# A change to a kernel

A Trainium2 kernel in Tile. Each change is traced through the code before it is run; then its result is given, and at the end why.

## The inputs

The reference program's inputs, by name, type and shape:

~~~text
x: float32 [6250, 256]
src: int32 [100000]
dst: int32 [100000]
edge_weight: float32 [100000]
L0_gnn_W0: float32 [256, 256]
L0_gnn_b0: float32 [256]
L0_gnn_g0: float32 [256]
L0_gnn_beta0: float32 [256]
L0_gnn_W1: float32 [256, 256]
L0_gnn_b1: float32 [256]
L0_gnn_g1: float32 [256]
L0_gnn_beta1: float32 [256]
L0_ffn_Wr: float32 [256, 8]
L0_ffn_br: float32 [8]
L0_ffn_ln_g: float32 [8, 256]
L0_ffn_ln_b: float32 [8, 256]
L0_ffn_W1: float32 [8, 256, 1024]
L0_ffn_b1: float32 [8, 1024]
L0_ffn_W2: float32 [8, 1024, 256]
L0_ffn_b2: float32 [8, 256]
L1_gnn_W_self: float32 [256, 256]
L1_gnn_b_self: float32 [256]
L1_gnn_W_msg: float32 [256, 256]
L1_gnn_b_msg: float32 [256]
L1_gnn_ln_gamma: float32 [256]
L1_gnn_ln_beta: float32 [256]
L1_ffn_attention_mask: float32 [8, 1, 1, 512]
L1_ffn_wr: float32 [256, 1]
L1_ffn_br: float32 [1]
L1_ffn_w1: float32 [256, 1024]
L1_ffn_b1: float32 [1024]
L1_ffn_w2: float32 [1024, 256]
L1_ffn_b2: float32 [256]
~~~

## The kernel

This version passes the check below. Parts that the changes do not touch are left out, as marked.

~~~python
from contextlib import ExitStack
import concourse.bass as bass
import concourse.tile as tile
from concourse import mybir
F32 = mybir.dt.float32
F16 = mybir.dt.float16
I32 = mybir.dt.int32
AF = mybir.ActivationFunctionType
OP = mybir.AluOpType
AX = mybir.AxisListType
PSUM = bass.MemoryType.PSUM
SYNC = mybir.DependencyInfo(mybir.DependencyClass.Sync, mybir.DependencyReason.DATA)
N = 6250
D = 256
E = 100000
P = 128
NB = 49
NPAD = NB * P
SB = 256
NI = 25
R = 18
NR = (E + R - 1) // R
JG = 7
NJG = NB // JG
IC = NI * R
SX = 16.0
SW = 64.0
EPS = 1e-5
FAR = 16384
NE = 8
HID = 1024
TB = 256
REG = NPAD + TB
NBLK = 56
ROW = 2 * D + 8
NPERM = NE * REG + TB
WC1 = 2 * 2 * HID + 24
WCOL = WC1 + 8 * 2 * D + D
C2 = (E + P - 1) // P
KK = N // 2 - 1
LEAD = 7
HOTJ = 5
REST = 42
ATB = 5
PARTS = [0], [1, 2], [3, 4, 5, 6]
PRE = -60
# ... lines 47 to 53 stand in the diff
def bc(ap, shape):
    return ap.to_broadcast(shape)
def bc_rows(ap, n):
    return bass.AP(tensor=ap.tensor, offset=ap.offset, ap=[[0, n], [1, ap.shape[1]]])
class K:
    def __init__(self, ctx, tc, A):
        self.ctx, self.tc, self.nc, self.A = ctx, tc, tc.nc, A
        self.ed, self.lin, self.rows = {}, {}, {}
    def pool(self, name, bufs=1, psum=False):
        if psum:
            return self.tc.tile_pool(name=name, bufs=bufs, space=PSUM)
        return self.tc.tile_pool(name=name, bufs=bufs)
    def consts(self):
        nc = self.nc
        cp = self.cp
        def iota(name, shape, pattern, base, cm, dt):
            f = cp.tile(shape, F32, name=name + "f")
            nc.gpsimd.iota(f, pattern=pattern, base=base, channel_multiplier=cm,
                           allow_small_or_imprecise_dtypes=True)
            if dt == F32:
                return f
            h = cp.tile(shape, F16, name=name)
            nc.vector.tensor_copy(h, f)
            return h
        self.pidx = iota("pidx", [P, 1], [[0, 1]], 0, 1, F32)
        jp = iota("jp", [P, P], [[1, P]], 0, -1, F32)
        self.jblk = iota("jblk", [P, NB], [[1, NB]], 0, 0, F32)
        self.iotaB = iota("iotaB", [P, NBLK], [[1, NBLK]], 0, 0, F32)
        self.identf = cp.tile([P, P], F32, name="identf")
        nc.vector.tensor_scalar(self.identf, jp, 0.0, None, op0=OP.is_equal)
        self.ident = cp.tile([P, P], F16, name="ident")
# ... lines 85 to 95 left out
    def rsqrt(self, out, var, n, eps, scale=1.0):
        nc = self.nc
        t = self.wk.tile([P, n], F32, name=f"rs{n}")
        s2 = 1.0 / (scale * scale)
        nc.vector.tensor_scalar(t, var, s2, eps * s2, op0=OP.mult, op1=OP.add)
        nc.gpsimd.tensor_tensor(out, t, self.mhalf[:, :n], op=OP.pow)
    def norm0(self, g, pool, low):
# ... lines 103 to 107 left out
        st = pool.tile([P, JG, 6], F32, name="st0")
        mv = pool.tile([P, JG, 2], F32, name="mv0")
        for c in range(JG):
            nc.vector.bn_stats(st[:, c, :], xb[:, c, :])
            yield 3
        for c in range(JG):
            nc.vector.bn_aggr(mv[:, c, :], st[:, c, :])
        yield 2
        t = pool.tile([P, JG], F32, name="t0")
        s2 = 1.0 / (SX * SX)
        nc.vector.tensor_scalar(t, mv[:, :, 1], s2, EPS * s2, op0=OP.mult, op1=OP.add)
        rs = pool.tile([P, JG], F32, name="rs0")
        yield 2
        nc.gpsimd.tensor_tensor(rs, t, self.mhalf[:, :JG], op=OP.pow)
        yield 6
        nm = pool.tile([P, JG], F32, name="nm0")
        nc.vector.scalar_tensor_tensor(nm, mv[:, :, 0], -1.0, rs, op0=OP.mult, op1=OP.mult)
        yield 2
        xf = pool.tile([P, JG, D], F32, name="xf", bufs=1)
        for c in range(JG):
            j = g * JG + c
            ap = dict(bias=nm[:, c:c + 1], scale=rs[:, c:c + 1])
            nc.scalar.activation(xf[:, c, :], xb[:, c, :], AF.Identity, **ap)
            nc.scalar.activation(self.x0hl[:, j, 0:D], xb[:, c, :], AF.Identity, **ap)
# ... lines 132 to 134 left out
    def windows(self, pool):
        nc, A = self.nc, self.A
        NH = A["heads"].shape[1]
        hi = pool.tile([P, NH], I32, name="hi")
        nc.sync.dma_start(hi, A["heads"])
        yield
        hb = pool.tile([P, NH], I32, name="hb")
        nc.vector.tensor_scalar(hb, hi, 7, None, op0=OP.arith_shift_right)
        for gs in PARTS:
# ... lines 144 to 155 left out
            idx = pool.tile([P, n], I32, name=f"idx{n}")
# ... lines 157 to 179 left out
    def edges(self, g, pool, late):
# ... lines 181 to 183 left out
        ti = pool.tile([P, JG, R], I32, name="ti")
        tj = pool.tile([P, JG, R], I32, name="tj")
# ... lines 186 to 260 left out
    def split(self, out_hi, out_lo, src, scale, tmp):
        nc = self.nc
        nc.vector.tensor_scalar(out_hi, src, scale, None, op0=OP.mult)
        nc.vector.scalar_tensor_tensor(out_lo, src, scale, out_hi, op0=OP.mult, op1=OP.subtract)
    def lin_weights(self, pool, tmp, name, scale):
# ... lines 266 to 272 left out
        self.split(h[:, :, 0, :], h[:, :, 1, :], f, scale, tmp)
    def row2(self, pool, tmp, names, scale):
# ... lines 275 to 286 left out
        self.split(hi, lo, f, scale, tmp)
# ... lines 288 to 298 left out
    def setup(self, big, tw):
# ... lines 300 to 314 left out
        for n in ("w0t", "w1t"):
            yield from self.lin_weights(big, tw, n, SW)
            yield 6
        for n, s in (("b0", SX * SW), ("b1", SX * SW), ("eb2", SW)):
            yield from self.row2(big if n != "eb2" else tw, tw, [n], s)
# ... lines 320 to 324 left out
        nc.vector.tensor_scalar(t[:, :, 10:12], t[:, :, 10:12], SX, None, op0=OP.mult)
# ... lines 326 to 348 left out
    def p4_pools(self, ctx):
        self.pa = ctx.enter_context(self.pool("pa", 2, True))
        self.p4 = ctx.enter_context(self.pool("p4", 1, True))
        self.px = ctx.enter_context(self.pool("px4", 1, True))
        self.pf = ctx.enter_context(self.pool("pf", 2, True))
        self.py = ctx.enter_context(self.pool("py", 1, True))
        self.w4 = ctx.enter_context(self.pool("w4", 1))
# ... lines 356 to 364 left out
    def build(self, i, g, d, s):
# ... lines 366 to 368 left out
        at = self.wa.tile([P, JG, SB], F16, name="at", bufs=ATB)
        for t in range(JG):
# ... lines 371 to 373 left out
            if t % 2 or t == JG - 1:
                nc.scalar.copy(at[:, t - t % 2:t + 1, 0:w], p[:, 0:t % 2 + 1, 0:w])
            if t == JG - 1:
                nc.sync.dma_start(self.AT[i, :, js, 0:w], at[:, :, 0:w])
            yield at
    def apply(self, i, j, first, last, at, xhl, extra, acc):
        nc = self.nc
        for h in range(min(2, NB - 2 * i)):
            w = at[:, j % JG, h * P:(h + 1) * P]
# ... lines 383 to 403 left out
    def linear(self, uT, W, brow):
        nc = self.nc
        ph = self.bank(1, (D,))
        nc.tensor.matmul(ph, self.ones, brow, start=True, stop=False)
        for k in range(2):
            for a, b in ((0, 0), (0, 1), (1, 0)):
                nc.tensor.matmul(ph, uT[:, a, k, :], W[:, k, b, :], start=False, stop=(k == 1 and a == 1))
        return ph
    def stats(self, ph, eps, s=""):
        nc, wp = self.nc, self.wp
        st = wp.tile([P, 6], F32, name="st" + s)
        mv = wp.tile([P, 2], F32, name="mv" + s)
        nc.vector.bn_stats(st, ph)
        nc.vector.bn_aggr(mv, st)
        t = wp.tile([P, 1], F32, name="ve" + s)
        nc.vector.tensor_scalar(t, mv[:, 1:2], eps, None, op0=OP.add)
        return t, mv
    def spread(self, todo, n, gen, slots):
        for k in slots:
            todo.setdefault(n + k, []).append(gen)
    def run_todo(self, todo, n=None):
        for m in (sorted(todo) if n is None else [n]):
            for f in todo.pop(m, []):
# ... lines 427 to 429 left out
    def graph(self, big, ewx):
        nc = self.nc
        todo = {}
# ... lines 433 to 435 left out
        self.Ew = ew.tile([P, NB, 2 * R], I32, name="Ew")
# ... lines 437 to 442 left out
        tiles = [(p, i, j) for p in range(last + 1) for i in range(NI) for j in parts[p]]
# ... lines 444 to 447 left out
        def steps(gen, k=999):
            for _ in range(k):
# ... lines 450 to 459 left out
        for _ in range(10):
# ... lines 461 to 463 left out
        for _ in self.edges(0, pool, False):
            pass
        self.at(todo, PRE + 4, win)
        self.at(todo, PRE + 5, norm)
        for t in range(JG):
            self.at(todo, PRE + 5 * t, self.bucket(0, t, pool, po, pr0, False))
        for p in range(last):
            k, m = len(PARTS[p + 1]), begin[p + 1] - begin[p]
            for q, g in enumerate(PARTS[p + 1]):
                for t in range(JG):
                    n = begin[p] + (m - REST) * (q * JG + t) // (k * JG)
                    if t == 0:
                        self.at(todo, max(n - 20, -20), self.edges(g, pool, True))
                    self.at(todo, n, self.bucket(g, t, pool, po, pr, True))
                self.at(todo, begin[p] + q * (m - 120) // k, self.norm0(g, n0, nc.gpsimd))
        for n in range(PRE, 0):
            self.tick(todo, n)
        pre.close()
        self.at(todo, 5, self.setup(big, bk.enter_context(self.pool("tw"))))
        ats = {}
        def builds():
            todo = [(i, j // JG) for p, i, j in tiles if j % JG == 0]
            hot = [self.hots(*todo.pop(0))]
            for p, i, j in tiles:
                if j % JG == 0:
                    b = self.build(i, j // JG, *hot.pop())
                if j % JG == HOTJ and todo:
                    hot.append(self.hots(*todo.pop(0)))
# ... lines 492 to 494 left out
        for _ in range(LEAD):
            next(b, None)
        for n, (p, i, j) in enumerate(tiles):
# ... lines 498 to 501 left out
            if j == parts[p][0]:
                acc = [self.pu.tile([P, D + 2], F32, name=f"acc{h}") for h in range(2)]
                for h in range(nt(i)):
                    if p < last:
                        self.at(todo, n + len(parts[p]) + 1 + 3 * h, self.partial(2 * i + h, acc[h], p))
                    else:
                        self.spread(todo, n + len(parts[p]) + 14 * h, self.post_a(2 * i + h, acc[h], True), self.SLOTS_A)
            next(b, None)
            self.apply(i, j, j == parts[p][0], j == parts[p][-1], ats[i, j // JG], self.x0hl, 1, acc)
            self.tick(todo, n)
# ... lines 512 to 514 left out
        def load(k):
            if k < NI * NJG:
                i, g = divmod(k, NJG)
                w = min(SB, NPAD - i * SB)
                at = self.wa.tile([P, JG, SB], F16, name="at", bufs=ATB)
                nc.sync.dma_start(at[:, :, 0:w], self.AT[i, :, g * JG:(g + 1) * JG, 0:w])
                ats[i, g] = at
        for k in range(ATB - 1):
            load(k)
        prep = self.prep_experts()
        for k in range(NI * NB):
            n = n0 + k
            i, j = divmod(k, NB)
            if j == 0:
                acc = [self.pu.tile([P, D + 2], F32, name=f"acc{h}") for h in range(2)]
                for h in range(nt(i)):
                    self.spread(todo, n + NB + 24 * h, self.post_b(2 * i + h, acc[h]), self.SLOTS_B)
            if j % JG == 0:
                load(k // JG + ATB - 1)
            self.apply(i, j, j == 0, j == NB - 1, ats[i, j // JG], self.x1hl, 0, acc)
            self.tick(todo, n)
            if k % 14 == 0:
                next(prep, None)
        while todo:
            n += 1
            self.tick(todo, n)
        for _ in prep:
# ... lines 542 to 547 left out
    def post_a(self, blk, acc, part=False):
# ... lines 549 to 551 left out
        if part:
            pa = [wp.tile([P, D + 1], F32, name="xr", bufs=2 * len(PARTS) - 2) for _ in PARTS[1:]]
# ... lines 554 to 573 left out
        ph = self.linear(uT, self.lin["w0t"], self.rows["b0"])
        yield
        t, mv = self.stats(ph, EPS * (SX * SW) ** 2)
        yield
        rs = wp.tile([P, 1], F32, name="rs")
        nc.gpsimd.tensor_tensor(rs, t, self.mhalf[:, :1], op=OP.pow)
        yield
        hn = wp.tile([P, D], F32, name="hn")
        nc.vector.tensor_scalar(hn, ph, mv[:, 0:1], rs, op0=OP.subtract, op1=OP.mult)
        yield
        nc.gpsimd.tensor_mul(hn, hn, self.g0)
        nc.gpsimd.tensor_add(hn, hn, self.be0)
        yield
        hh = wp.tile([P, D], F32, name="h")
        nc.scalar.activation(hh, hn, AF.Silu)
        nc.scalar.activation(self.x1hl[:, blk, 0:D], hh, AF.Copy, scale=SX)
        hs = wp.tile([P, D], F32, name="hs")
        nc.scalar.activation(hs, hh, AF.Copy, scale=SX)
        nc.gpsimd.tensor_sub(self.x1hl[:, blk, D:2 * D], hs, self.x1hl[:, blk, 0:D])
        nc.sync.dma_start(self.H1F[blk * P:(blk + 1) * P, :], hs)
    def post_b(self, blk, acc):
# ... lines 595 to 610 left out
        ph = self.linear(uT, self.lin["w1t"], self.rows["b1"])
        yield
        t, mv = self.stats(ph, EPS * (SX * SW) ** 2)
        yield
        rs = wp.tile([P, 1], F32, name="rs")
        nc.gpsimd.tensor_tensor(rs, t, self.mhalf[:, :1], op=OP.pow)
        yield
        hn = wp.tile([P, D], F32, name="hn")
        nc.vector.tensor_scalar(hn, ph, mv[:, 0:1], rs, op0=OP.subtract, op1=OP.mult)
        yield
        nc.gpsimd.tensor_mul(hn, hn, self.g1)
        nc.gpsimd.tensor_add(hn, hn, self.be1)
        yield
        hh = wp.tile([P, D], F32, name="h")
        nc.scalar.activation(hh, hn, AF.Silu)
# ... lines 626 to 630 left out
        t, mv = self.stats(x1, EPS, "b")
        yield
        rs = wp.tile([P, 1], F32, name="rsb")
        nc.gpsimd.tensor_tensor(rs, t, self.mhalf[:, :1], op=OP.pow)
        yield
        nm = wp.tile([P, 1], F32, name="nm")
        nc.vector.scalar_tensor_tensor(nm, mv[:, 0:1], -1.0, rs, op0=OP.mult, op1=OP.mult)
        xt = wp.tile([P, D], F32, name="xt")
        nc.scalar.activation(xt, x1, AF.Identity, bias=nm, scale=rs)
        yield
        t, mv = self.stats(xt, EPS, "c")
        rs = wp.tile([P, 1], F32, name="rsc")
        nc.gpsimd.tensor_tensor(rs, t, self.mhalf[:, :1], op=OP.pow)
# ... lines 644 to 648 left out
        xT = wp.tile([P, 2, P], F32, name="xT")
        nc.scalar.copy(xT, pX)
        rs2 = wp.tile([P, 1], F32, name="rs2")
        nc.vector.tensor_scalar(rs2, rs, SX, None, op0=OP.mult)
        nm = wp.tile([P, 1], F32, name="nmc")
        nc.vector.scalar_tensor_tensor(nm, mv[:, 0:1], -1.0, rs2, op0=OP.mult, op1=OP.mult)
        xn = wp.tile([P, D], F32, name="xn")
        nc.scalar.activation(xn, xt, AF.Identity, bias=nm, scale=rs2)
        yield
        pr = self.bank(2, (24,))
        for k in range(2):
            nc.tensor.matmul(pr[:, 0:8], xT[:, k, :], self.Wr[:, k, :], start=(k == 0), stop=(k == 1))
# ... lines 661 to 683 left out
        nc.scalar.activation(th, dl, AF.Tanh, scale=0.5)
# ... lines 685 to 691 left out
        pi = wp.tile([P, 2], I32, name="pi", bufs=3)
# ... lines 693 to 698 left out
        for k in range(2):
            nc.gpsimd.memset(self.spacer, 0.0)
            st = nc.gpsimd.indirect_dma_start(
                out=self.PERM, out_offset=bass.IndirectOffsetOnAxis(ap=pi[:, k:k + 1], axis=0),
                in_=rf, in_offset=None)
            if self.scat and k:
                self.tc.declare_no_dep(st.ins, self.scat[-1].ins, reason="rows of another expert")
            if len(self.scat) > 1:
                self.tc.add_manual_dep(st.ins, self.scat[-2].ins.name, SYNC, reason="one scatter at a time may be open")
            self.scat.append(st)
# ... lines 709 to 729 left out
    def block_map(self, pool, ps):
# ... lines 731 to 733 left out
        ri = pool.tile([P, 8], I32, name="rbi")
# ... lines 735 to 740 left out
        ci = pool.tile([P, 8], I32, name="ci")
# ... lines 742 to 769 left out
        self.ebi = self.cp.tile([P, NBLK], I32, name="ebi")
        nc.vector.tensor_copy(self.ebi, self.ebf)
        self.roi = self.cp.tile([P, NBLK], I32, name="roi")
        nc.vector.tensor_copy(self.roi, ro)
    def experts(self):
        nc, tc = self.nc, self.tc
        W, XR, XT, HH, IDX, WT = {}, {}, {}, {}, {}, {}
        def load(b):
            if b >= NBLK:
                return
            e = nc.sync.value_load(self.ebi[0:1, b:b + 1], min_val=0, max_val=NE - 1)
            r = nc.sync.value_load(self.roi[0:1, b:b + 1], min_val=0, max_val=NE * REG)
            XR[b] = self.wx.tile([P, 2, ROW // 2], F32, name="xrw", bufs=4)
            nc.sync.dma_start(XR[b], self.PERM[bass.ds(r, TB), :].rearrange("(m p) c -> p m c", p=P))
            for n, (o, m) in enumerate(((0, WC1), (WC1, WCOL))):
                w = self.wx.tile([P, (m - o) // 2], F32, name=f"wt{n}", bufs=3)
                W[b, n] = w.bitcast(F16)
                nc.sync.dma_start(w, self.WPK[bass.ds(e, 1), :, o // 2:m // 2].rearrange("e p c -> p (e c)"))
        def turn(b):
# ... lines 789 to 798 left out
            XT[b] = self.wx.tile([P, 2, 2, TB], F16, name="xT", bufs=2)
            gb = W[b, 0][:, 4 * HID + 16:WC1].bitcast(F32)
            xe = self.wx.tile([P, 2, TB], F32, name="xe")
            for k in range(2):
                nc.scalar.activation(xe[:, k, :], pT[:, 0, k, :], AF.Identity, bias=gb[:, 2 + k:3 + k],
                                     scale=gb[:, k:k + 1])
# ... lines 805 to 820 left out
            IDX[b] = self.wx.tile([P, 2], I32, name="ti", bufs=3)
            nc.vector.tensor_scalar(IDX[b], z, -1.0, None, op0=OP.add)
        def hidden(b):
            w = W[b, 0]
            bias = w[:, 4 * HID:WC1].bitcast(F32)
            HH[b] = self.wx.tile([P, 2, 8, TB], F16, name="hh", bufs=2)
            for c in range(0, 8, 2):
                ph = self.ph.tile([P, 2, TB], F32, name="ph")
                hf = self.wx.tile([P, 2, TB], F32, name="hf", bufs=3)
                for d in range(2):
                    n = 0
                    for k in range(2):
                        for a, q in ((0, 0), (0, 1), (1, 0)):
                            o = (k * 2 + q) * HID + (c + d) * P
                            nc.tensor.matmul(ph[:, d, :], w[:, o:o + P], XT[b][:, a, k, :], start=(n == 0), stop=(n == 5))
                            n += 1
                for d in range(2):
                    nc.scalar.activation(hf[:, d, :], ph[:, d, :], AF.Gelu, bias=bias[:, c + d:c + d + 1],
                                         scale=1.0 / (SX * SW))
# ... lines 840 to 844 left out
                py = self.py.tile([P, D], F32, name="py")
# ... lines 846 to 856 left out
        load(0)
        load(1)
        turn(0)
        prep = self.prep4()
        for b in range(NBLK + 1):
            if b < NBLK:
                load(b + 2)
# ... lines 864 to 868 left out
        for _ in prep:
            pass
    def prep4(self):
        nc, A, b4, tw = self.nc, self.A, self.b4, self.tw4
        self.srci = b4.tile([P, C2], I32, name="srci")
        nc.sync.dma_start(self.srci, A["src2"])
        yield
        di = tw.tile([P, C2], I32, name="di")
# ... lines 877 to 886 left out
        self.wrv, self.brv = self.vec(b4, "wrv"), self.vec(b4, "brv")
# ... lines 888 to 890 left out
        yield from self.row2(b4, tw, ["bself", "bmsg"], SX * SW)
        yield
        yield from self.row2(b4, tw, ["fb2"], SW)
# ... lines 894 to 915 left out
        yield from self.flag2(tw)
        self.ws = b4.tile([P, NB], F32, name="ws")
        self.mask = b4.tile([P, NB], F32, name="mask")
    def norm2(self):
        nc = self.nc
        self.wk = self.w2
        for g in range(NB // JG):
# ... lines 923 to 925 left out
            st = self.w2.tile([P, JG, 6], F32, name="st2")
            mv = self.w2.tile([P, JG, 2], F32, name="mv2")
            for c in range(JG):
                nc.vector.bn_stats(st[:, c, :], xb[:, c, :])
                nc.vector.bn_aggr(mv[:, c, :], st[:, c, :])
            rs = self.w2.tile([P, JG], F32, name="rs2")
            self.rsqrt(rs, mv[:, :, 1], JG, EPS, SX)
            nm = self.w2.tile([P, JG], F32, name="nm2")
            nc.vector.scalar_tensor_tensor(nm, mv[:, :, 0], -1.0, rs, op0=OP.mult, op1=OP.mult)
            xf = self.w2.tile([P, JG, D], F32, name="xf2", bufs=2)
            for c in range(JG):
                nc.scalar.activation(xf[:, c, :], xb[:, c, :], AF.Identity, bias=nm[:, c:c + 1], scale=rs[:, c:c + 1])
# ... lines 938 to 948 left out
    def flag2(self, pool):
# ... lines 950 to 954 left out
        for c in range(C2):
# ... lines 956 to 960 left out
            else:
                runs.append([c, c + 1, v])
        for n, (a, b, v) in enumerate(runs):
            nc.gpsimd.memset(lo[:, a:b], float(v[0]))
            nc.gpsimd.memset(hi[:, a:b], float(v[1]))
            if n % 8 == 7:
                yield
        yield
        nc.vector.tensor_tensor(lo, self.dstf, lo, op=OP.is_ge)
        yield
        nc.vector.tensor_tensor(hi, self.dstf, hi, op=OP.is_lt)
        yield
        nc.vector.tensor_mul(lo, lo, hi)
        yield
        nc.vector.tensor_scalar(hi, self.dstf, float(FAR), None, op0=OP.is_equal)
        yield
        nc.vector.tensor_add(lo, lo, hi)
        yield
        nc.vector.tensor_mul(hi, self.w8, self.w8)
        yield
        nc.vector.tensor_scalar(hi, hi, (SU * WMAX) ** 2, None, op0=OP.is_lt)
        yield
        nc.vector.tensor_mul(lo, lo, hi)
        yield
        c = pool.tile([P, 1], F32, name="fc2")
        nc.vector.tensor_reduce(c, lo, op=OP.add, axis=AX.X)
        ch = pool.tile([P, 1], F16, name="fh2")
        nc.vector.tensor_copy(ch, c)
        yield
        pf = self.pk.tile([P, 1], F32, name="pc")
        nc.tensor.matmul(pf, self.ones, ch, start=True, stop=True)
        yield
        self.fl2 = self.cp.tile([P, 1], I32, name="fl2")
# ... lines 994 to 1007 stand in the diff
            nc.vector.tensor_mul(s, s, v)
            yield 1
            nc.vector.scalar_tensor_tensor(out, s, 1.5, y, op0=OP.add, op1=OP.mult)
            yield 1
# ... lines 1012 to 1021 stand in the diff
        assert not todo or min(todo) >= n
        for gen in todo.pop(n, []):
# ... lines 1024 to 1033 stand in the diff
            G = {"g": g, "n": n, "done": 0, "b0": sum(self.GS[:g])}
            blocks += [(G, q) for q in range(n)]
        if agg is not None:
            for j, (G, q) in enumerate(blocks):
                if q == 0:
                    gen = self.group(G)
                    next(gen)
                u = self.w4.tile([P, D], F32, name="u4", bufs=2)
                nc.sync.dma_start(u, agg[j * P:(j + 1) * P, 0:D])
                nc.vector.tensor_scalar(u, u, SU, None, op0=OP.mult)
                for _ in self.post2(G, q, u):
                    pass
                if q == G["n"] - 1:
                    for _ in gen:
                        pass
# ... lines 1049 to 1055 stand in the diff
        wr = wctx.enter_context(self.pool("wr"))
        rng = [self.chunk_range(j) for j in range(NB)]
        raw, ring, todo = {}, {}, {}
        nxt = [0, 0]
        def gathers(upto):
            while nxt[0] < min(upto, C2):
                c = nxt[0]
                raw[c] = wr.tile([P, D], F32, name="raw", bufs=RAW)
                nc.gpsimd.indirect_dma_start(out=raw[c], out_offset=None, in_=self.XN2,
                                             in_offset=bass.IndirectOffsetOnAxis(ap=self.srci[:, c:c + 1], axis=0))
                nxt[0] += 1
        def weighted(upto):
            while nxt[1] < min(upto, C2):
                c = nxt[1]
                gathers(c + RAW)
                t, w, f = wr.tile([P, 2, D], F16, name="rows", bufs=RING), self.w8[:, c:c + 1], raw.pop(c)
                nc.scalar.activation(t[:, 0, :], f, AF.Copy, scale=w)
                nc.vector.scalar_tensor_tensor(t[:, 1, :], f, w, t[:, 0, :], op0=OP.mult, op1=OP.subtract)
                ring[c] = t
                nxt[1] += 1
        hot = {}
        def onehots():
            for j in range(NB):
                lo, hi = rng[j]
                dr = self.w4.tile([P, 32], F16, name="dr", bufs=3)
                nc.vector.tensor_scalar(dr[:, 0:hi - lo], self.dstf[:, lo:hi], float(-P * j), None, op0=OP.add)
                for c0 in range(lo, hi, OT):
                    T = min(OT, hi - c0)
                    d = self.w4.tile([P, P, OT], F16, name="d4", bufs=HOTS + 2)
                    nc.vector.tensor_tensor(d[:, :, 0:T], bc(dr[:, None, c0 - lo:c0 - lo + T], [P, P, T]),
                                            self.iotaO[:, :, 0:T], op=OP.is_equal)
                    hot[j, c0] = d
                    yield
        hots = onehots()
        for _ in range(HOTS):
            next(hots)
        n = 0
        weighted(rng[0][1])
        for j, (G, q) in enumerate(blocks):
            if q == 0:
                gen = self.group(G)
                next(gen)
            lo, hi = rng[j]
# ... lines 1099 to 1104 stand in the diff
            for c in range(lo, hi):
                if (c - lo) % OT == 0:
                    next(hots, None)
                    d = hot.pop((j, c))
                weighted(hi + -(-(nhi - hi) * (c - lo + 1) // (hi - lo)))
                for a in range(2):
                    nc.tensor.matmul(pa, d[:, :, (c - lo) % OT], ring[c][:, a, :], start=(c == lo and a == 0),
                                     stop=(c == hi - 1 and a == 1))
# ... lines 1113 to 1122 stand in the diff
    def post2(self, G, q, agg, wait=1):
        nc, w4 = self.nc, self.w4
        j = G["b0"] + q
        xu = w4.tile([P, 2, D], F32, name="xu4", bufs=2)
        nc.sync.dma_start(xu[:, 0, :], self.XN2[j * P:(j + 1) * P, :])
        yield wait
        nc.scalar.copy(xu[:, 1, :], agg)
        yield 3
        yield from self.acquire("px")
        pT = self.px.tile([P, 4, P], F32, name="pT")
# ... lines 1133 to 1149 stand in the diff
        nc.vector.bn_aggr(G["mv"][:, q, :], G["st"][:, q, :])
        G["done"] += 1
# ... lines 1152 to 1181 stand in the diff
                nc.vector.tensor_tensor(hn[:, i], hn[:, i], bc(w[:, None, :], [P, i.stop - i.start, D]), op=op)
                yield 2
        yield 5
# ... lines 1185 to 1192 stand in the diff
        for q in range(n):
            nc.vector.bn_stats(st[:, q, :], x2[:, q, :])
            yield 1 + q % 2
        for q in range(n):
            nc.vector.bn_aggr(mv[:, q, :], st[:, q, :])
        yield 1
# ... lines 1199 to 1227 stand in the diff
        nc.vector.tensor_scalar(nm[:, 0:n], nm[:, 0:n], 1.0 / SX, None, op0=OP.mult)
        yield 6
        for q in range(n):
            nc.scalar.activation(hn[:, q, :], x2[:, q, :], AF.Identity, bias=nm[:, q:q + 1], scale=rs[:, q:q + 1])
            yield 1
        nc.sync.dma_start(self.BASE[b0 * P:(b0 + n) * P, :].rearrange("(c p) f -> p c f", p=P), h)
        self.locks.remove("chain")
        zT = w4.tile([P, 2, 2, 4 * P], F16, name="zT4")
        yield from self.acquire("ffn")
        for q in range(0, n, 2):
            m = min(2, n - q)
            yield from self.acquire("px")
            pT = self.px.tile([P, 4, P], F32, name="pT").rearrange("p a b -> p (a b)").bitcast(F16)
            pT = pT.rearrange("p (a k c) -> p a k c", a=2, k=2)
            for e in range(m):
                for a in range(2):
                    for k in range(2):
                        nc.tensor.transpose(pT[:, a, k, e * P:(e + 1) * P], zh[:, q + e, a, k * P:(k + 1) * P], self.ident)
            yield 2
# ... lines 1247 to 1252 stand in the diff
        for c in range(10):
            if c < 8:
                pf[c] = self.pf.tile([P, 4 * P], F32, name="pf4")
                m = 0
                for k in range(2):
                    for a, b in ((0, 0), (0, 1), (1, 0)):
                        nc.tensor.matmul(pf[c][:, 0:N4], self.F1[:, k, b, c * P:(c + 1) * P], zT[:, a, k, 0:N4],
                                         start=(m == 0), stop=(m == 5))
# ... lines 1261 to 1266 stand in the diff
                hf[c - 1] = w4.tile([P, 4 * P], F32, name="hf4", bufs=2)
                act = dict(bias=self.fb1[:, c - 1:c], scale=1.0 / sc)
                nc.scalar.activation(hf[c - 1][:, 0:N4], pf[c - 1][:, 0:N4], AF.Gelu_apprx_tanh, **act)
                nc.scalar.activation(hh[:, 0, c - 1, 0:N4], pf[c - 1][:, 0:N4], AF.Gelu_apprx_tanh, **act)
            yield self.pace(1)
        yield self.pace(2)
        for q in range(n):
            py = self.py.tile([P, D], F32, name="py4")
            nc.tensor.matmul(py, self.ones, self.rows["fb2"], start=True, stop=False)
            for c in range(8):
                for a, b in ((0, 0), (0, 1), (1, 0)):
                    nc.tensor.matmul(py, hh[:, a, c, q * P:(q + 1) * P], self.F2[:, c, b, :], start=False,
# ... lines 1279 to 1284 stand in the diff
        self.locks.remove("ffn")
        G["y"] = True
    def select(self, pool, psum, ready):
        nc = self.nc
        big = -3.0e38
        shl = pool.tile([P, 8, 15], I32, name="shl")
        i16 = pool.tile([P, 15], I32, name="si16")
        nc.gpsimd.iota(i16, pattern=[[1, 15]], base=1, channel_multiplier=0)
        for r in range(8):
            nc.vector.tensor_scalar(shl[:, r, :], i16, 28 - 4 * r, None, op0=OP.logical_shift_left)
        def to_float(bits, key, n):
            s = pool.tile([P, n], I32, name=f"sb{n}")
            nc.vector.tensor_scalar(s, key, 31, -1, op0=OP.arith_shift_right, op1=OP.bitwise_xor)
            nc.vector.tensor_scalar(s, s, -2 ** 31, None, op0=OP.bitwise_or)
            nc.vector.tensor_tensor(bits, s, key, op=OP.bitwise_xor)
        th0 = pool.tile([P, 15], I32, name="sth0")
        to_float(th0, shl[:, 0, :], 15)
        one = pool.tile([P, NB], F32, name="sone")
        nc.vector.memset(one, 1.0)
        v = pool.tile([P, 1], F32, name="sv")
        nc.vector.tensor_scalar(v, self.pidx, float(N - (NB - 1) * P), None, op0=OP.is_lt)
        nb = pool.tile([P, 1], F32, name="snb")
        nc.vector.tensor_scalar(nb, v, -big, big, op0=OP.mult, op1=OP.add)
        while not ready():
            yield 1
        self.tail = False
        w = pool.tile([P, NB], F32, name="sws")
        nc.vector.tensor_copy(w, self.ws)
        last = w[:, NB - 1:NB]
        nc.vector.tensor_scalar(last, last, v, nb, op0=OP.mult, op1=OP.add)
        kb = pool.tile([P, 1], I32, name="skb")
        full = [P, 15, NB]
        for r in range(8):
# ... lines 1318 to 1320 left out
            else:
                th = pool.tile([P, 15], I32, name="sth")
# ... lines 1323 to 1333 left out
            mi = pool.tile([P, 1], I32, name="smi")
# ... lines 1335 to 1338 left out
            else:
                nc.vector.scalar_tensor_tensor(kb, mi, sh, kb, op0=OP.logical_shift_left, op1=OP.bitwise_xor)
            yield TAIL[1]
        t = kb.bitcast(F32)
        gt = pool.tile([P, NB], F32, name="sgt")
        nc.vector.tensor_scalar(gt, w, t, None, op0=OP.is_gt)
        eq = pool.tile([P, NB], F16, name="seq")
        nc.vector.tensor_scalar(eq, w, t, None, op0=OP.is_equal)
        c1 = pool.tile([P, 1], F32, name="sc1")
        nc.vector.tensor_reduce(c1, gt, op=OP.add, axis=AX.X)
        c2 = pool.tile([P, 1], F16, name="sc2")
        nc.vector.tensor_copy(c2, c1)
        pc = psum()
        nc.tensor.matmul(pc[:, 63:64], self.ones, c2, start=True, stop=True)
        need = pool.tile([P, 1], F32, name="sneed")
        nc.vector.tensor_scalar(need, pc[:, 63:64], -1.0, float(KK), op0=OP.mult, op1=OP.add)
        pe = psum()
        nc.tensor.matmul(pe[:, 0:NB], self.ones, eq, start=True, stop=True)
        inc = pool.tile([P, NB], F32, name="sinc")
        nc.vector.tensor_tensor_scan(inc, one, pe[:, 0:NB], 0.0, OP.mult, OP.add)
        nc.vector.tensor_tensor(inc, inc, pe[:, 0:NB], op=OP.subtract)
        pr = psum()
        nc.tensor.matmul(pr[:, 0:NB], self.stri, eq, start=True, stop=True)
        nc.vector.tensor_tensor(inc, inc, pr[:, 0:NB], op=OP.add)
        ok = pool.tile([P, NB], F32, name="sok2")
        nc.vector.tensor_scalar(ok, inc, need, None, op0=OP.is_lt)
        nc.vector.tensor_mul(ok, ok, eq)
        nc.vector.tensor_add(self.mask, gt, ok)
        self.selected = True
    def finish(self, pool, ready, done):
        nc, out = self.nc, self.A["out"]
# ... lines 1370 to 1389 stand in the diff
                nc.scalar.activation(yw[:, c, :], yw[:, c, :], AF.Copy, scale=m[:, c:c + 1])
            nc.gpsimd.tensor_scalar(yw[:, 3, :], yw[:, 3, :], m[:, 3:4], None, op0=OP.mult)
            nc.gpsimd.tensor_tensor(bs[:, 3, :], yw[:, 3, :], bs[:, 3, :], op=OP.add)
            for c in range(4, JG):
                nc.vector.scalar_tensor_tensor(bs[:, c, :], yw[:, c, :], m[:, c:c + 1], bs[:, c, :], op0=OP.mult, op1=OP.add)
            nc.vector.tensor_tensor(bs[:, 0:3, :], yw[:, 0:3, :], bs[:, 0:3, :], op=OP.add)
            n = min(N - g * JG * P, JG * P)
            q = n // P
            r0 = g * JG * P
# ... lines 1399 to 1405 stand in the diff
            z = q.tile([P, 10, 260], F32, name="z")
            nc.vector.memset(z, 0.0)
            for c in range(5):
                nc.sync.dma_start(self.AGG[c * 10 * P:(c + 1) * 10 * P, :].rearrange("(c p) f -> p c f", p=P), z)
            trash = q.tile([P, 1], F32, name="trash")
            nc.vector.tensor_scalar(trash, self.pidx, float(NPAD), None, op0=OP.add)
            with tc.For_i(0, C2 * P, P) as e:
                ri = q.tile([P, 1], I32, name="ri")
                ci = q.tile([P, 1], I32, name="ci")
                nc.sync.dma_start(ri, self.A[row][bass.ds(e, P), :])
                nc.sync.dma_start(ci, self.A[col][bass.ds(e, P), :])
                g = q.tile([P, 260], F32, name="g")
                nc.vector.memset(g, 1.0)
                off = bass.IndirectOffsetOnAxis(ap=ci[:, 0:1], axis=0)
                nc.gpsimd.indirect_dma_start(out=g[:, 0:D], out_offset=None, in_=table, in_offset=off)
                if weighted:
                    w = q.tile([P, 1], F32, name="w")
                    nc.sync.dma_start(w, self.A["wf"][bass.ds(e, P), :])
                    nc.vector.tensor_scalar(g[:, 0:D], g[:, 0:D], w[:, 0:1], None, op0=OP.mult)
                cur = q.tile([P, 260], F32, name="cur")
                nc.gpsimd.indirect_dma_start(out=cur, out_offset=None, in_=self.AGG,
                                             in_offset=bass.IndirectOffsetOnAxis(ap=ri[:, 0:1], axis=0))
                rf = q.tile([P, 1], F32, name="rf")
                nc.vector.tensor_copy(rf, ri)
                pt = ps.tile([P, P], F32, name="spt")
                nc.tensor.transpose(pt, rf.to_broadcast([P, P]), self.identf)
                eq = q.tile([P, P], F32, name="eq")
                nc.vector.tensor_scalar(eq, pt, rf[:, 0:1], None, op0=OP.is_equal)
                pv = ps.tile([P, 260], F32, name="spv")
                nc.tensor.matmul(pv[:, 0:D + 1], eq, g[:, 0:D + 1], start=True, stop=True)
                nc.vector.tensor_add(cur[:, 0:D + 1], cur[:, 0:D + 1], pv[:, 0:D + 1])
# ... lines 1437 to 1443 left out
                oi = q.tile([P, 1], I32, name="oi")
# ... lines 1445 to 1447 left out
    def slow_posts(self, post):
        for b in range(NB):
            acc = self.wp.tile([P, D + 1], F32, name="sacc")
            self.nc.sync.dma_start(acc, self.AGG[b * P:(b + 1) * P, 0:D + 1])
            for _ in post(b, acc):
                pass
def body(tc, A):
    with ExitStack() as ctx:
# ... lines 1456 to 1470 left out
        with ExitStack() as c1:
# ... lines 1472 to 1477 left out
            k.fl1 = cp.tile([P, 1], I32, name="fl1")
# ... lines 1479 to 1503 left out
        with ExitStack() as c1:
            b4 = k.b4 = c1.enter_context(k.pool("b4"))
            with ExitStack() as c2:
# ... lines 1507 to 1512 left out
                k.ph = c2.enter_context(k.pool("phx", 4, True))
# ... lines 1514 to 1530 left out
def layout(inputs):
# ... lines 1532 to 1540 left out
    tail = np.concatenate([np.zeros((P, R), src.dtype), np.full((P, R), FAR, dst.dtype)], 1)
    a["win"] = np.concatenate([win, tail], 0)
# ... lines 1543 to 1565 left out
    a["wrv"], a["brv"] = np.ascontiguousarray(g("L1_ffn_wr").T), g("L1_ffn_br")[None]
# ... lines 1567 to 1570 left out
def kernel(**inputs):
    import numpy as _np
    import concourse.bacc as _bacc
    from concourse.bass_utils import run_bass_kernel_spmd as _run
# ... lines 1575 to 1585 left out
~~~

## The check

Each version is built for the chip and then run in the instruction-level simulator with its race detector on. The run must end, and the outputs must be finite and agree with the reference within bounds. A version can fail by a data race, a semaphore race, a deadlock, NaN or inf, wrong values, a read of memory that it has not written, or a refusal by the build. The simulator fills memory that was never written with NaN and refuses most reads of bytes that still belong to an earlier tile. Tile gives a tile its slot at its first write; tiles of one tag take their slots in the order in which the code first writes them, while other ready work may be reordered; a deadlock over slots is found when the kernel is built.

## Change 1, to the kernel above

~~~diff
--- before.py
+++ after.py
@@ -47,7 +47,10 @@
 OT = 8
 RING = 56
 RAW = 16
-TAIL = 2, 8
+TAIL = 1, 8
+PH = 2
+HOLD = 0
+FIN = 3
 HOTS = 2
 SU = 8.0
 WMAX = 30.0
@@ -994,14 +997,14 @@
         nc.vector.tensor_scalar(self.fl2, pf, float(C2 * P), None, op0=OP.is_equal)
     def rsq(self, out, v, n):
         nc = self.nc
-        i = self.w4.tile([P, n], I32, name=f"rqi{n}")
+        i = self.w4.tile([P, n], I32, name=f"rqi{n}", bufs=2)
         nc.vector.tensor_scalar(i, v.bitcast(I32), 1, None, op0=OP.arith_shift_right)
         yield 1
         nc.vector.tensor_scalar(i, i, -1.0, float(0x5F3759DF), op0=OP.mult, op1=OP.add)
         nc.vector.tensor_scalar(v, v, -0.5, None, op0=OP.mult)
         yield 1
         y = i.bitcast(F32)
-        s = self.w4.tile([P, n], F32, name=f"rqs{n}")
+        s = self.w4.tile([P, n], F32, name=f"rqs{n}", bufs=2)
         for _ in range(3):
             nc.vector.tensor_mul(s, y, y)
             yield 1
@@ -1012,10 +1015,13 @@
             y = out
     def pace(self, d):
         return d * (TAIL[0] if self.tail else 1)
-    def acquire(self, name):
-        while name in self.locks:
+    def held(self):
+        while self.hold:
             yield 1
-        self.locks.add(name)
+    def acquire(self, name, n=1):
+        while self.locks.count(name) >= n:
+            yield 1
+        self.locks.append(name)
     def at(self, todo, n, gen):
         todo.setdefault(n, []).append(gen)
     def tick(self, todo, n):
@@ -1024,10 +1030,10 @@
             d = next(gen, None)
             if d:
                 self.at(todo, n + d, gen)
-    GS = [4] * 11 + [3, 2]
+    GS = [4] * 10 + [3, 2, 2, 2]
     def part4(self, agg=None):
         nc = self.nc
-        self.locks, self.ph_owner, self.tail, self.selected = set(), None, False, False
+        self.locks, self.tail, self.hold, self.selected = [], False, False, False
         psum = lambda: self.pa.tile([P, D], F32, name="pa4")[:, 0:64]
         blocks = []
         for g, n in enumerate(self.GS):
@@ -1049,7 +1055,7 @@
             for _ in self.select(self.w4, psum, lambda: True):
                 pass
             with self.pool("fs") as fs:
-                for _ in self.finish(fs, lambda: True, lambda: True):
+                for _ in self.finish(fs, lambda: True, lambda g: True):
                     pass
             return
         wctx = ExitStack()
@@ -1099,6 +1105,7 @@
             nhi = rng[j + 1][1] if j + 1 < NB else C2
             pa = self.pa.tile([P, D], F32, name="pa4")
             end = n + hi - lo
+            self.hold = j >= NB - HOLD
             self.at(todo, n, self.post2(G, q, pa, hi - lo + 2))
             if q == G["n"] - 1:
                 self.at(todo, end + 12, gen)
@@ -1113,10 +1120,11 @@
                 self.tick(todo, n)
                 n += 1
         wctx.close()
-        self.tail = True
+        self.tail, self.hold = True, False
+        done = lambda g: all(G.get("y") for G, q in blocks[g * JG:(g + 1) * JG])
         with self.pool("fs") as fs:
             self.at(todo, n, self.select(self.w4, psum, lambda: all(G.get("ws") for G, q in blocks)))
-            self.at(todo, n, self.finish(fs, lambda: self.selected, lambda: all(G.get("y") for G, q in blocks)))
+            self.at(todo, n, self.finish(fs, lambda: self.selected, done))
             while todo:
                 self.tick(todo, n)
                 n += 1
@@ -1133,17 +1141,21 @@
         for k in range(4):
             nc.tensor.transpose(pT[:, k, :], xu[:, k // 2, k % 2 * P:k % 2 * P + P], self.identf)
         yield 3
+        yield from self.acquire("xT", 2)
         xT = w4.tile([P, 4, P], F32, name="xT4", bufs=2)
         nc.scalar.copy(xT, pT)
         self.locks.remove("px")
         yield 4
-        while self.ph_owner not in (None, G["g"]):
+        if q % 2 == 0:
+            yield from self.acquire("ph", PH)
+            G["ph"].append(self.p4.tile([P, 2, D], F32, name="ph4", bufs=PH))
+        while len(G["ph"]) <= q // 2:
             yield 1
-        self.ph_owner = G["g"]
-        ph = G["ph"][:, q, :]
+        ph = G["ph"][q // 2][:, q % 2, :]
         nc.tensor.matmul(ph, self.ones, self.rows["bself"], start=True, stop=False, skip_group_check=True)
         for k in range(4):
             nc.tensor.matmul(ph, xT[:, k, :], self.Wsm[:, k, :], start=False, stop=(k == 3), skip_group_check=True)
+        self.locks.remove("xT")
         yield 5
         nc.vector.bn_stats(G["st"][:, q, :], ph)
         yield 2
@@ -1152,30 +1164,32 @@
     def group(self, G):
         nc, w4 = self.nc, self.w4
         n, b0 = G["n"], G["b0"]
-        G["ph"] = self.p4.tile([P, 4, D], F32, name="ph4")
-        G["st"] = w4.tile([P, 4, 6], F32, name="st4")
-        G["mv"] = w4.tile([P, 4, 2], F32, name="mv4")
+        G["ph"] = []
+        G["st"] = w4.tile([P, 4, 6], F32, name="st4", bufs=3)
+        G["mv"] = w4.tile([P, 4, 2], F32, name="mv4", bufs=3)
         yield
         half = [slice(q, min(q + 2, n)) for q in range(0, n, 2)]
         sc = SX * SW
         while G["done"] < n:
             yield 1
-        yield from self.acquire("chain")
-        x2 = w4.tile([P, 4, D], F32, name="x2g")
+        yield from self.acquire("chain", 2)
+        x2 = w4.tile([P, 4, D], F32, name="x2g", bufs=2)
         nc.sync.dma_start(x2[:, 0:n, :], self.X1F[b0 * P:(b0 + n) * P, :].rearrange("(c p) f -> p c f", p=P))
-        v = w4.tile([P, 4], F32, name="v4")
+        v = w4.tile([P, 4], F32, name="v4", bufs=2)
         nc.vector.tensor_scalar(v[:, 0:n], G["mv"][:, 0:n, 1], EPS * sc * sc, None, op0=OP.add)
         yield 1
-        rs = w4.tile([P, 4], F32, name="r4")
+        rs = w4.tile([P, 4], F32, name="r4", bufs=2)
         yield from self.rsq(rs[:, 0:n], v[:, 0:n], n)
-        nm = w4.tile([P, 4], F32, name="nm4")
+        nm = w4.tile([P, 4], F32, name="nm4", bufs=2)
         nc.vector.scalar_tensor_tensor(nm[:, 0:n], G["mv"][:, 0:n, 0], -1.0, rs[:, 0:n], op0=OP.mult, op1=OP.mult)
         yield 2
-        hn = w4.tile([P, 4, D], F32, name="hn4")
+        hn = w4.tile([P, 4, D], F32, name="hn4", bufs=2)
         for q in range(n):
-            nc.scalar.activation(hn[:, q, :], G["ph"][:, q, :], AF.Identity, bias=nm[:, q:q + 1], scale=rs[:, q:q + 1])
+            nc.scalar.activation(hn[:, q, :], G["ph"][q // 2][:, q % 2, :], AF.Identity, bias=nm[:, q:q + 1],
+                                 scale=rs[:, q:q + 1])
+            if q % 2 or q == n - 1:
+                self.locks.remove("ph")
             yield 1
-        self.ph_owner = None
         yield 1
         for i in half:
             for w, op in ((self.gam, OP.mult), (self.bet, OP.add)):
@@ -1185,8 +1199,8 @@
         h = hn[:, 0:n, :]
         nc.scalar.activation(h, h, AF.Gelu)
         yield 4
-        st = w4.tile([P, 4, 6], F32, name="st5")
-        mv = w4.tile([P, 4, 2], F32, name="mv5")
+        st = w4.tile([P, 4, 6], F32, name="st5", bufs=2)
+        mv = w4.tile([P, 4, 2], F32, name="mv5", bufs=2)
         for i in half:
             nc.vector.tensor_tensor(x2[:, i], x2[:, i], hn[:, i], op=OP.add)
             yield 2
@@ -1199,29 +1213,29 @@
         s2 = 1.0 / (SX * SX)
         nc.vector.tensor_scalar(v[:, 0:n], mv[:, 0:n, 1], s2, EPS * s2, op0=OP.mult, op1=OP.add)
         yield 1
-        rs = w4.tile([P, 4], F32, name="r5")
+        rs = w4.tile([P, 4], F32, name="r5", bufs=2)
         yield from self.rsq(rs[:, 0:n], v[:, 0:n], n)
-        nm = w4.tile([P, 4], F32, name="nm5")
+        nm = w4.tile([P, 4], F32, name="nm5", bufs=2)
         nc.vector.scalar_tensor_tensor(nm[:, 0:n], mv[:, 0:n, 0], -1.0, rs[:, 0:n], op0=OP.mult, op1=OP.mult)
         yield 10
-        z = w4.tile([P, 4, D], F32, name="z4")
+        z = w4.tile([P, 4, D], F32, name="z4", bufs=2)
         zz = z[:, 0:n, :]
         for q in range(n):
             nc.scalar.activation(z[:, q, :], x2[:, q, :], AF.Identity, bias=nm[:, q:q + 1], scale=rs[:, q:q + 1])
             yield 1
-        zh = w4.tile([P, 4, 2, D], F16, name="zh4", bufs=2)
+        yield from self.acquire("zh", 3)
+        zh = w4.tile([P, 4, 2, D], F16, name="zh4", bufs=3)
         nc.scalar.copy(zh[:, 0:n, 0, :], zz)
         yield 2
         for i in half:
             nc.vector.tensor_tensor(zh[:, i, 1, :], z[:, i], zh[:, i, 0, :], op=OP.subtract)
             yield 2
-        sc1 = w4.tile([P, D], F32, name="scr4")
         for q in range(n):
-            nc.vector.scalar_tensor_tensor(sc1, z[:, q, :], 1.0 / SX, self.wrv, op0=OP.mult, op1=OP.mult,
+            nc.vector.scalar_tensor_tensor(z[:, q, :], z[:, q, :], 1.0 / SX, self.wrv, op0=OP.mult, op1=OP.mult,
                                            accum_out=self.ws[:, b0 + q:b0 + q + 1])
             yield 1 + q % 2
         nc.vector.tensor_scalar(self.ws[:, b0:b0 + n], self.ws[:, b0:b0 + n], self.brv[:, 0:1], None, op0=OP.add)
-        wy = w4.tile([P, 4], F32, name="wy4", bufs=3)
+        wy = w4.tile([P, 4], F32, name="wy4", bufs=6)
         nc.vector.tensor_scalar(wy[:, 0:n], self.ws[:, b0:b0 + n], 1.0 / SW, None, op0=OP.mult)
         G["ws"] = True
         nc.vector.tensor_scalar(rs[:, 0:n], rs[:, 0:n], 1.0 / SX, 1.0, op0=OP.mult, op1=OP.add)
@@ -1247,6 +1261,7 @@
             nc.scalar.copy(zT[:, :, :, q * P:(q + m) * P], pT[:, :, :, 0:m * P])
             self.locks.remove("px")
             yield 1
+        self.locks.remove("zh")
         N4 = n * P
         hh = w4.tile([P, 2, 8, 4 * P], F16, name="hh4")
         pf, hf = {}, {}
@@ -1261,6 +1276,7 @@
                         m += 1
                         if m == 3:
                             yield self.pace(2)
+                            yield from self.held()
             if c >= 2:
                 nc.vector.tensor_sub(hh[:, 1, c - 2, 0:N4], hf[c - 2][:, 0:N4], hh[:, 0, c - 2, 0:N4])
             if 1 <= c < 9:
@@ -1279,6 +1295,7 @@
                                      stop=(c == 7 and a == 1))
                 if c % 2:
                     yield self.pace(2)
+                    yield from self.held()
             y = w4.tile([P, D], F32, name="yw4", bufs=2)
             nc.scalar.activation(y, py, AF.Copy, scale=wy[:, q:q + 1])
             nc.sync.dma_start(self.YW[(b0 + q) * P:(b0 + q + 1) * P, :], y)
@@ -1370,20 +1387,21 @@
         t = {}
         def load(g):
             rows = slice(g * JG * P, (g + 1) * JG * P)
-            bs = pool.tile([P, JG, D], F32, name=f"bs{g}")
+            bs = pool.tile([P, JG, D], F32, name=f"bs{g % (NJG - 1)}")
             nc.sync.dma_start(bs, self.BASE[rows, :].rearrange("(c p) f -> p c f", p=P))
-            yw = pool.tile([P, JG, D], F32, name=f"yw{g}")
+            yw = pool.tile([P, JG, D], F32, name=f"yw{g % (NJG - 1)}")
             nc.sync.dma_start(yw, self.YW[rows, :].rearrange("(c p) f -> p c f", p=P))
             t[g] = bs, yw
-        for g in range(NJG - 2):
-            yield 12
-            load(g)
-        while not (ready() and done()):
-            yield 1
-        for g in range(NJG):
-            if g == 0:
-                load(NJG - 2)
-                load(NJG - 1)
+        g = 0
+        while g < NJG:
+            k = len(t)
+            if k < NJG - (g == 0) and done(k):
+                load(k)
+                yield 1 if ready() else 12
+                continue
+            if g == k or not ready():
+                yield 1
+                continue
             bs, yw = t[g]
             m = self.mask[:, g * JG:(g + 1) * JG]
             for c in range(3):
@@ -1399,7 +1417,8 @@
             nc.sync.dma_start(out[r0:r0 + q * P, :].rearrange("(c p) f -> p c f", p=P), bs[:, 0:q, :])
             if n % P:
                 nc.sync.dma_start(out[r0 + q * P:r0 + n, :], bs[0:n % P, q, :])
-            yield 1
+            g += 1
+            yield FIN
     def slow_agg(self, row, col, table, weighted):
         nc, tc = self.nc, self.tc
         with self.pool("sl", 1) as q, self.pool("slp", 1, True) as ps:
~~~

### Trace

1. Hunks in order.
   - Constants: `TAIL` becomes 1, 8; `PH`, `HOLD`, `FIN` are new.
   - `rsq`: tags `rqi{n}` and `rqs{n}` get 2 slots.
   - `held` is new. `acquire(name, n)` counts entries in a list.
   - `GS` ends 3, 2, 2, 2. `locks` is a list and `ph_owner` is gone.
   - `part4`: `hold`, per-group `done(g)`.
   - `post2`: lock "xT" (2); `ph4` becomes [P, 2, D] per pair of blocks, 2 slots, lock "ph".
   - `group`: "chain" (2); 2 slots for x2g, v4, r4, nm4, hn4, st5, mv5, r5, nm5, z4; 3 for st4, mv4, zh4; 6 for wy4; `scr4` is replaced by an in-place write of z; lock "zh" (3).
   - `finish`: tags `bs{g % 6}`, `yw{g % 6}`, with a new load loop.

2. Constants and lists. `self.hold = j >= NB - HOLD` is j >= 49, false for every j up to 48, so `held` never yields. The sum of `GS` is 40+3+2+2+2 = 49 = NB. `list.remove` deletes one entry, matching one `append`; `.add` stood only in `acquire`. Closed.

3. PSUM. `ph4` was 4·256·4 = 4096 bytes, two banks. It is now 2048 bytes twice, two banks. With pa 2, px 1, pf 2, py 1 the total is 8, all of PSUM. Does `start=True` for the odd block harm the even one in the same bank? The Trainium skill's PSUM page says the flag clears bits over the bank, not data. The even block's ones/`k` matmuls are emitted without a yield through `stop=(k == 3)`, and TensorE writes land in issue order, so its sum is complete. A VectorE read of one half beside a PE write of the other is the same tile and bank, and Tile serializes that pair. For n = 3 the second tile's odd half is neither written nor read.

4. Lock "ph" balance. Block q even acquires once. `if q % 2 or q == n - 1: self.locks.remove("ph")` gives two removals for n = 4 (q = 1, 3), two for n = 3 (q = 1, 2), one for n = 2. The even counts are 2, 2, 1. Removal follows the activation that reads the pair, so the next `ph4` matmul is traced after the last reader of the slot.

5. Slot counts against locks.
   - x2g, hn4, z4, v4, r4, nm4, r5, nm5, st5 and mv5 are first written after "chain" (2). Their last reads, the `Identity` into hn and the BASE store, precede `self.locks.remove("chain")`. Two slots fit.
   - `rqi`/`rqs` live inside one `rsq` call, at most one per chain holder.
   - st4/mv4 are first written after a ph is held and last read at nm4, before that ph goes back. At most two groups hold one, so three slots fit.
   - zh4 is written after "zh" (3) and last read by the transposes before its removal.
   - wy4 is written by zh holders and read to the end of ffn: 3 + 1 ffn holder past the removal = 4, under 6.
   - xT4 is written after "xT" (2), and its matmuls precede the removal.

6. Can the locks form a cycle? Candidate: post2 holds px and wants xT; two others hold xT and want ph; ph is held by a group wanting "chain"; chain holders want "zh"; a zh holder in ffn wants px. Such a ring would spin for ever in `while todo`. A second danger: in `tick`, a waiter re-adds itself one tick ahead, behind entries scheduled earlier, so a newcomer overtakes old px waiters. If G+1's q = 0 and q = 1 both took xT before G's q = 3, G could not finish. Whether waits grow that long needs timing.

7. Trip, n = 4, about 782/49 = 16 chunks plus a shared boundary chunk: take 17 ticks per block as an estimate (the exact ranges come from `chunk_range`, which is left out). On that estimate, a group starting at T: block q's copy is at T+17q+19, px at +22, release at +25, ph wanted at +29. So ph is wanted at T+29, 46, 63, 80; the last bn_aggr is at T+87. The chain starts at T+88; rsq costs 11, so hn activations begin near T+102 and the pairs return near T+103 and T+105. The next group's q = 0 wants ph at T+97 and waits about 6 ticks, holding one xT and no px. Its q = 1 reaches px at T+107. The stall is far below the 32 ticks that step 6's overtaking requires.

8. Later locks. A chain lasts near 95 ticks, T+88 to T+183. The next groups ask at T+156 and T+224, so two holders suffice. zh is taken near T+162. ffn costs 6 for zT, 26 for the c loop, 2, and 32 for py, about 66 against a period of 68. Backlog does not build, and zh holders stay at one or two.

9. Last trips. Let A have n = 3 at T, then n = 2 groups B, C, D at T+51, T+85, T+119. The preceding chain ends near T+115. A holds chain T+71–156, B 115–190, C 156–231, D from 190. A's ph go back near T+88, and B's q = 0 (wanting at T+80) waits 8 ticks. C wants one at T+114, when B holds the only other. B releases near T+132 and D wants at T+148. An ffn with n = 2 takes 47 against 34, so a small queue forms; zh may be waited for, but px is then free, so the ring in step 6 lacks its px link. After the block loop nothing new enters, and the chain drains.

10. Does post2's delay disturb xu4 (2 slots) or pa4 (2)? The third block's xu DMA comes at 34 ticks, the first block's transposes at 22; the few ticks of px wait fit. The copy from pa precedes `acquire("px")`, so it is undelayed.

11. In-place z: `scalar_tensor_tensor(z[:, q, :], z[:, q, :], ...)`. Output and input coincide element for element. The earlier readers of z, `zh[:, i, 0]` and the subtract, are traced before; nobody reads z later, since hn is rebuilt from x2. The accumulator still goes to ws column b0+q. `G["ws"]` follows all of a group's columns; `select` waits for every group.

12. `finish`. With g = 0, loads go to k = 5 (`NJG - (g == 0)` = 6). `load(6)` reuses bs0/yw0 only after g = 1, when group 0's reads and output stores are traced, so the slot wait points backwards. Can g reach k without a tile? `if g == k or not ready()` yields. `done(k)` covers blocks 7k..7k+6; `y` is set after the YW stores, and BASE is stored earlier in the same generator, so every DRAM read is traced after its write. The first load can come only once its seven blocks are done; each miss yields 1, so the loop cannot spin inside one tick.

13. Slow path: each post2 runs to its end before the next, and the group drains at its last block. For n = 4 the two ph acquisitions meet empty counts, and xT and px are given back. `lambda g: True` matches the new call.

14. SBUF: w4 gains 4·4096 − 1024 = 15360 bytes plus small tiles under 1 KiB. `fs` drops two 7168-byte tiles, −14336. At the tail that nets below 2 KiB. In the block loop `wr` holds 72 KiB against 84 KiB for `fs`, 12 KiB of margin relative to the tail. The w4 and constant totals are left out, so the sum cannot be formed.

15. Weighing: no printed line breaks order, slots or balance. The riskiest access is the new `ph4` pair, taken while an xT lock is held. It is closed by the `self.locks.remove("ph")` after the reading activations and by the short waits of step 7. Remaining doubt lies in unseen space totals and unseen chunk ranges. The forecast is a pass.

Verdict before the run: it passes the check (chance of passing: 75 in 100).

### Result

The version passed the check.

## Why change 1 passed

A near version deadlocked:

~~~text
DeadlockException: Deadlock detected!
Tile py4_57343 (needed by I-57344, InstMatmult from kernel.py::1292) is waiting for a slot of tag 'py4' (without tag= or offset=, a tile's tag is its name) of pool 'py' (bufs=1); all of that tag's slots are held by py4_57280.
Tile wy4_57299 (needed by I-57300, InstTensorScalarPtr from kernel.py::1240) is waiting for a slot of tag 'wy4' (without tag= or offset=, a tile's tag is its name) of pool 'w4' (bufs=3); all of that tag's slots are held by wy4_56250, wy4_56892, wy4_57120.
If the tiles on a line above must be live at the same time, raise bufs= for their tag or give some of them another tag.
  line 1602, in kernel: with tile.TileContext(nc) as tc:
~~~

From that version to this one:

~~~diff
--- before.py
+++ after.py
@@ -48,7 +48,7 @@
 RING = 56
 RAW = 16
-TAIL = 2, 8
+TAIL = 1, 8
 PH = 2
-HOLD = 4
+HOLD = 0
 FIN = 3
 HOTS = 2
@@ -1231,11 +1231,10 @@
             nc.vector.tensor_tensor(zh[:, i, 1, :], z[:, i], zh[:, i, 0, :], op=OP.subtract)
             yield 2
-        sc1 = w4.tile([P, D], F32, name="scr4")
         for q in range(n):
-            nc.vector.scalar_tensor_tensor(sc1, z[:, q, :], 1.0 / SX, self.wrv, op0=OP.mult, op1=OP.mult,
+            nc.vector.scalar_tensor_tensor(z[:, q, :], z[:, q, :], 1.0 / SX, self.wrv, op0=OP.mult, op1=OP.mult,
                                            accum_out=self.ws[:, b0 + q:b0 + q + 1])
             yield 1 + q % 2
         nc.vector.tensor_scalar(self.ws[:, b0:b0 + n], self.ws[:, b0:b0 + n], self.brv[:, 0:1], None, op0=OP.add)
-        wy = w4.tile([P, 4], F32, name="wy4", bufs=3)
+        wy = w4.tile([P, 4], F32, name="wy4", bufs=6)
         nc.vector.tensor_scalar(wy[:, 0:n], self.ws[:, b0:b0 + n], 1.0 / SW, None, op0=OP.mult)
         G["ws"] = True
~~~

The place most likely to break is the `wy4` tag, which feeds the feed-forward stage. A group first writes `wy4` after `acquire("zh", 3)`, and the last read is `scale=wy[:, q:q + 1]`, before `self.locks.remove("ffn")`. The zh lock is returned earlier, after the transposes, so four groups can hold a live `wy4`: three zh holders and one ffn holder past its zh release.

The rule, from the code, the check's text and the message: where the read that would free a slot is itself held up behind the write that waits for it, a tag needs at least as many slots as tiles live at once in traced order. `bufs=6` covers four; the near version's `bufs=3` does not. Its message shows this: `wy4_57299` waits while `wy4_56250`, `wy4_56892` and `wy4_57120` hold all three slots. `py4_57343` waits for `py4_57280`, whose reader also reads a `wy`.

Likely the blocked `wy` write held VectorE's later `rs` and `nm` updates, then the hn activation, and behind it the y activations that would free a `py4` and then a `wy4` tile; the message does not name that chain.

`HOLD = 4` and `TAIL = 2, 8` let ffn fall behind, and `HOLD = 0` and `TAIL = 1, 8` remove those two delays. These, the in-place z and the `wy4` slots, four edits in all, were made together, so which alone suffices is not run. Six slots cover the count of four on any timing.

On a chip. No chip run of this version is shown, and a pass in the simulator leaves that open.

The trace in hindsight. The forecast was right. Step 5 decided it: "3 + 1 ffn holder past the removal = 4, under 6" is the count the near version violates with three slots. Step 7's "32 ticks" is 34 with its own 17-tick blocks: 107 − 73. Step 9's "A holds chain T+71–156" is T+71–159, since n = 3 takes 88 ticks, and "C 156–231" becomes 159–234. By step 7's own count A's pairs go back at T+86 and T+87, so B's q = 0 waits 6 ticks, not 8. Step 13's second ph acquisition meets a count of 1, not an empty one; it passes because 1 is under `PH = 2`. The pass settles the space total of step 14 and the lock ring of step 6. Steps 7 to 9 used an estimate of 17 ticks per block for the chunk ranges, and step 14 left-out totals.

To carry over. When a change lets more groups overlap under counting locks, count each tag's live tiles from first write to last read across every lock they outlive, and compare with `bufs`; do not rely on pacing constants.
